# A change to a kernel

A Trainium2 kernel in raw Bass. Each change is traced through the code before it is run; then its result is given, and at the end why.

## The inputs

From the reference program:

~~~python
kernel_name = 'mk_adj_preln_d2_adj_128_7fbbe4'
~~~

The reference program's inputs, by name, type and shape:

~~~text
x: float32 [16, 1024, 128]
adj: float32 [16, 1024, 1024]
nodemask: int32 [16, 1024]
L0_gnn_W0: float32 [128, 128]
L0_gnn_b0: float32 [128]
L0_gnn_W1: float32 [128, 128]
L0_gnn_b1: float32 [128]
L0_gnn_W2: float32 [128, 128]
L0_gnn_b2: float32 [128]
L1_gnn_Wr1: float32 [128, 128]
L1_gnn_Wx1: float32 [128, 128]
L1_gnn_b1: float32 [128]
L1_gnn_g1: float32 [128]
L1_gnn_be1: float32 [128]
L1_gnn_Wr2: float32 [128, 128]
L1_gnn_Wx2: float32 [128, 128]
L1_gnn_b2: float32 [128]
L1_gnn_g2: float32 [128]
L1_gnn_be2: float32 [128]
L1_gnn_Wr3: float32 [128, 128]
L1_gnn_Wx3: float32 [128, 128]
L1_gnn_b3: float32 [128]
L1_gnn_g3: float32 [128]
L1_gnn_be3: float32 [128]
L1_gnn_Wl: float32 [384, 128]
L1_gnn_bl: float32 [128]
~~~

## The kernel

This version passes the check below. Parts that the changes do not touch are left out, as marked.

~~~python
from contextlib import ExitStack
import numpy as np
import concourse.bass as bass
from concourse import mybir
F32 = mybir.dt.float32
F32R = mybir.dt.float32r
F16 = mybir.dt.float16
BF16 = mybir.dt.bfloat16
FP8 = mybir.dt.float8e4
U8 = mybir.dt.uint8
I32 = mybir.dt.int32
ALU = mybir.AluOpType
ACT = mybir.ActivationFunctionType
AXX = mybir.AxisListType.X
G = 16
N = 1024
D = 128
NK = 8
# ... lines 19 to 28 left out
def bc(ap, n):
    return ap.unsqueeze(2).to_broadcast([ap.shape[0], ap.shape[1], n])
def blk(k):
    return slice(k * 128, k * 128 + 128)
def half(j):
    return slice(j * 512, j * 512 + 512)
def flat2(t):
    return t[:].rearrange("p k d -> p (k d)")
def over_rows(row):
    return row.unsqueeze(1).to_broadcast([128, NK, 128])
class Scope:
    def __init__(self, nc, ctx, name, bank=None):
        self.nc, self.ctx, self.name, self.bank, self.taken = nc, ctx, name, bank, 0
    def sb(self, name, shape, dt=F32):
        return self.ctx.enter_context(self.nc.sbuf_tensor(f"{self.name}_{name}", shape, dt))
    def ps(self, name, shape, dt=F32):
        return self.ctx.enter_context(self.nc.psum_tensor(f"{self.name}_{name}", shape, dt))
    def sems(self, names):
        names = names.split()
        if self.bank is None:
            return {n: self.ctx.enter_context(self.nc.semaphore(f"{self.name}_{n}")) for n in names}
        first, self.taken = self.taken, self.taken + len(names)
        assert self.taken <= len(self.bank)
        return dict(zip(names, self.bank[first:]))
# ... lines 53 to 67 left out
def build(nc, A):
    with ExitStack() as top:
        def sb(name, shape, dt=F32):
            return top.enter_context(nc.sbuf_tensor(name, shape, dt))
        C = {}
        C["ident"] = sb("ident", [128, 128])
# ... lines 74 to 80 left out
        C["mf"] = sb("mf", [128, 128])
# ... lines 82 to 84 left out
        S = {}
        for n in ("x1", "z1", "z2", "ag1", "ag2"):
# ... lines 87 to 97 left out
        C["W"] = sb("W", [128, 12, 128])
        C["rows"] = sb("rows", [128, 10, 128])
        C["cols"] = sb("cols", [128, 6])
        C["rdeg"] = sb("rdeg", [128, G, NK])
        C["rho"] = sb("rho", [128, G, NK])
        C["mf2"] = sb("mf2", [128, G * NK])
# ... lines 104 to 109 left out
        C["part"] = [C["adj"][2 + g // NK][:, g % NK, :] for g in range(G)]
        layer1_third(nc, A, C, S)
        final(nc, A, C, S)
def setup(nc, A, C):
    with ExitStack() as ctx:
        P = Scope(nc, ctx, "s", C["bank"][1])
        S = P.sems("mask ident low upper mine fills")
# ... lines 117 to 121 left out
        def pool(e):
            e.memset(C["ident"][:], 0.0).then_inc(S["fills"], 1)
            e.memset(t[:, 0, :], 0.0).then_inc(S["fills"], 1)
            e.wait_ge(S["fills"], 1)
            e.affine_select(out=C["ident"][:], in_=C["ident"][:], compare_op=ALU.not_equal, fill=1.0, base=0,
                            pattern=[[-1, 128]], channel_multiplier=1).then_inc(S["ident"], 1)
# ... lines 128 to 130 left out
            e.wait_ge(S["ident"], 1)
            e.wait_ge(S["low"], 1)
            e.tensor_tensor(t[:, 1, :], t[:, 0, :], C["ident"][:], ALU.add).then_inc(S["upper"], 1)
        def dve(e):
# ... lines 135 to 141 left out
            e.tensor_copy(C["mf"][:], mi[:]).then_inc(S["mine"], 1)
            e.wait_ge(S["mine"], 2)
            e.tensor_scalar(C["mv"][:], C["mf"][:], 0.0, None, ALU.not_equal)
            e.memset(C["two1"][:, 1:2], 1.0)
            e.memset(C["zero1"][:, 1:2], 1.0)
            e.wait_ge(S["ident"], 1)
            e.tensor_copy(C["ident8"][:], C["ident"][:], saturate=False)
# ... lines 149 to 154 left out
def weights(nc, A, C):
    with ExitStack() as ctx:
        P = Scope(nc, ctx, "w")
        S = P.sems("loads")
        def sp(e):
            e.dma_start(C["W"][:], A["W"]).then_inc(S["loads"], 16)
            e.dma_start(C["rows"][:], A["rows"].partition_broadcast(128)).then_inc(S["loads"], 16)
            e.dma_start(C["cols"][:], A["cols"]).then_inc(S["loads"], 16)
            e.wait_ge(S["loads"], 48)
        def dve(e):
            e.memset(C["onesf"][:], 1.0)
            e.tensor_tensor(C["mf2"][:], C["mf"][:], C["mf"][:], ALU.mult)
        run(nc, dve=dve, sp=sp)
def col8(t, g):
    return t[:, g * NK:g * NK + NK]
class DilationPlan:
    def __init__(self, out):
        self.out, self.pend, self.signs = out, [], []
        self.fills, self.filled, self.rows = [(k, i, h) for k in range(NK) for i in range(Q) for h in range(2)], 0, 0
# ... lines 174 to 200 left out
    def rowload(self):
        self.out.append(("row", self.rows))
        self.signs.append(("sign", self.rows))
        self.rows += 1
# ... lines 205 to 249 left out
    at, width = 0.0, sum(s[0] for s in dil.stages)
# ... lines 251 to 302 left out
def layer0(nc, A, C, S):
    with ExitStack() as ctx:
        P = Scope(nc, ctx, "a", C["bank"][0])
        E = P.sems("w xl xld xs tln relu ph hr sq cl nrm rn vn tnh nh nl cos ew agg ev tpost xadd "
                   "bst bag lnsd lnrs lnr " + " ".join(f"adj{i}{k}" for i in range(2) for k in range(NK)))
        T = P.sems("ats0 ats1 at af0 af1 af2 sign low au x ct ru vr sd v8 wd av b1 rw tr kp kps0 kps1")
        W, rows = P.sb("W", [128, 3, 128]), P.sb("rows", [128, 3, 128])
# ... lines 310 to 317 left out
        acc = [P.ps(f"acc{i}", [128, 512]) for i in range(2)]
        cos = [P.ps(f"cos{i}", [128, 512]) for i in range(2)]
        pp = P.ps("pp", [128, NK, 128])
        lnst, lnmv = P.sb("lnst", [128, NK, 6]), P.sb("lnmv", [128, NK, 2])
        lnsd, lnrs = P.sb("lnsd", [128, NK]), P.sb("lnrs", [128, NK])
        ss, s2, s3, rn = (P.sb(n, [128, NK]) for n in ("rnss", "rns2", "rns3", "rnrn"))
# ... lines 324 to 339 left out
        Dp = P.ps("D", [128, 2, 512])
# ... lines 341 to 351 left out
        def sp(e):
            clear(e, C["bank"][1])
            e.dma_start(W[:], A["W"][:, 0:3, :]).then_inc(E["w"], 16)
            e.dma_start(rows[:], A["rows"][0:3, :].partition_broadcast(128)).then_inc(E["w"], 16)
            for kind, *a in plan:
                if kind == "adjload":
# ... lines 358 to 360 left out
                    e.dma_start(adj[g % 2][:, k, :], A["adjT"][g, blk(k), :]).then_inc(E[f"adj{g % 2}{k}"], 16)
                elif kind == "lnload":
# ... lines 363 to 365 left out
                    e.dma_start(flat2(tmp), A["x"][g]).then_inc(E["xl"], 16)
                elif kind == "xfirst":
                    e.dma_start(flat2(xt), A["x"][a[0]]).then_inc(E["xld"], 16)
                elif kind == "xload":
# ... lines 370 to 374 left out
                    e.dma_start(flat2(xt), A["x"][g]).then_inc(E["xld"], 16)
                elif kind == "postb":
                    g = UNITS[a[0]][0]
                    e.wait_ge(E["xadd"], g + 1)
                    e.dma_start(S["x1"][g], flat2(xt)).then_inc(E["xs"], 16)
                elif kind == "fill":
# ... lines 381 to 384 left out
                    e.dma_start(ats[h][:], A["adjT"][quad * Q + i][half(h), blk(k)].rearrange(
                        "(q p) n -> p q n", p=128)).then_inc(T[f"ats{h}"], 16)
                elif kind == "row":
# ... lines 388 to 391 left out
                    e.dma_start(af[r % 3][:], A["adj"][n // NK * Q + i, blk(n % NK), half(j)]).then_inc(
# ... lines 393 to 400 left out
        def pool(e):
            for kind, *a in plan:
                if kind == "fill":
# ... lines 404 to 408 left out
                    e.tensor_scalar(AT[i][:, 4 * h:4 * h + 4, blk(k)].bitcast(U8), ats[h][:], 0.0, ONE8,
                                    ALU.is_gt, ALU.mult).then_inc(T["at"], 1)
        def pe(e):
            def transposes(src, done):
                for k in range(NK):
                    t = e.transpose(pp[:, k, :], src(k), C["ident"][:])
# ... lines 415 to 417 left out
            for kind, *a in plan:
# ... lines 419 to 426 left out
                elif kind == "ha":
# ... lines 428 to 436 left out
                    for k in range(NK):
                        t = e.matmul(pp[:, k, :], hT[g % 2][:, blk(k)], W[:, i, :], start=True, stop=True)
# ... lines 439 to 443 left out
                elif kind == "posta":
# ... lines 445 to 447 left out
                    transposes(lambda k: hT[UNITS[u][0] % 2][:, blk(k)], E["tpost"])
                elif kind == "cos":
# ... lines 450 to 456 left out
                    e.matmul(cos[j][:], n[:, blk(k)], n[:, half(j)], start=True, stop=False)
                    e.matmul(cos[j][:], n[:, blk(k)], m[:, half(j)], start=False, stop=False)
                    e.matmul(cos[j][:], m[:, blk(k)], n[:, half(j)], start=False, stop=True).then_inc(E["cos"], 1)
# ... lines 460 to 467 left out
                elif kind == "first":
# ... lines 469 to 477 left out
                    for q in others:
                        e.matmul(rank(i)[:, 132:134], AT[i][:, q, blk(k)], (C["two1"] if q < k else C["zero1"])[:],
                                 start=(q == others[0]), stop=(q == others[-1]))
                    count(i, AT[i][:, k, blk(k)])
# ... lines 482 to 489 left out
                elif kind == "wide":
# ... lines 491 to 501 left out
                    for q in range(4 * j, 4 * j + 4):
                        t = e.matmul(Dp[:, j, q * 128 - j * 512:512],
                                     Sd[i][K % 2][:] if q == k else AT[i][:, q, blk(k)],
                                     C["UL"][:, 0:512 - (q * 128 - j * 512)], start=(q == 4 * j),
                                     stop=(q == 4 * j + 3), skip_group_check=True)
                    t.then_inc(T["wd"], 1)
                elif kind == "mask":
                    m, = a
                    quad, i, q = m // 32, m % 32 // NK, m % NK
                    for j in range(2):
# ... lines 512 to 516 left out
                        for b in range(4):
                            t = e.matmul(Dp[:, j, blk(b)], R[i][:, 4 * j + b, blk(q)], C["ident8"][:],
                                         start=True, stop=True)
                        t.then_inc(T["tr"], 1)
        def act(e):
            for kind, *a in plan:
# ... lines 523 to 526 left out
                elif kind == "lnc":
# ... lines 528 to 531 left out
                    e.activation(hT[g % 2][:], flat2(pp), ACT.Relu).then_inc(E["relu"], 1)
                elif kind == "hb":
# ... lines 534 to 536 left out
                    for k in range(NK):
                        t = e.activation(tmp[:, k, :], H[:, k, :], ACT.Square, accum_out=ss[:, k:k + 1])
                    t.then_inc(E["sq"], 1)
                elif kind == "hc":
                    u, = a
                    e.wait_ge(E["cl"], u + 1)
                    e.activation(s3[:], s2[:], ACT.Sqrt).then_inc(E["nrm"], 1)
                elif kind == "hf":
# ... lines 545 to 548 left out
                    e.activation(nh[u % 2][:], flat2(pp), ACT.Copy).then_inc(E["nh"], 1)
                elif kind == "evac":
                    u, j = a
                    e.wait_ge(E["agg"], 16 * u + 15 + j)
                    e.activation(hT[u % 2][:, half(j)], acc[j][:],
                                 ACT.Relu if UNITS[u][1] < 2 else ACT.Copy).then_inc(E["ev"], 1)
# ... lines 555 to 562 left out
                elif kind == "rule":
                    n, r = a
                    e.wait_ge(T["ru"], ticks(n, r) + (10 if r == 0 else 9))
                    for i in range(Q):
                        e.activation(vr[:, i, :], rank(i)[:, 0:128], ACT.Abs, bias=sm["b2"][:, i:i + 1],
                                     scale=sm["sc"][:, i:i + 1]).then_inc(T["vr"], 1)
                elif kind == "wide":
# ... lines 570 to 576 left out
                    e.activation(v[c % 3][:], Dp[:, j, :], ACT.Abs,
                                 bias=b1[:, i:i + 1] if j else sm["b"][:, i:i + 1],
                                 scale=sm["sc"][:, i:i + 1]).then_inc(T["av"], 1)
                    if j == 0:
                        if n:
                            e.wait_ge(T["av"], 8 * (n - 1) + 2 * i + 2)
                        e.activation(b1[:, i:i + 1], Dp[:, 0, 511:512], ACT.Identity, bias=sm["b"][:, i:i + 1],
                                     scale=sm["sc"][:, i:i + 1]).then_inc(T["b1"], 1)
        def dve(e):
# ... lines 586 to 588 left out
            for kind, *a in plan:
# ... lines 590 to 613 left out
                elif kind == "hb":
# ... lines 615 to 620 left out
                    e.tensor_tensor(Hr[u % 2][:], pp[:], over_rows(rows[:, UNITS[u][1], :]), ALU.add).then_inc(E["hr"], 1)
                elif kind == "hc":
                    u, = a
                    e.wait_ge(E["sq"], u + 1)
                    e.tensor_scalar(s2[:], ss[:], 1e-24, None, ALU.max).then_inc(E["cl"], 1)
                elif kind == "hd":
                    u, = a
                    e.wait_ge(E["nrm"], u + 1)
                    e.reciprocal(rn[:], s3[:]).then_inc(E["rn"], 1)
                    e.wait_ge(E["rn"], u + 1)
                    e.tensor_tensor(tmp[:], Hr[u % 2][:], bc(rn[:], 128), ALU.mult).then_inc(E["vn"], 1)
                elif kind == "ho":
                    u, = a
                    e.wait_ge(E["nh"], u + 1)
                    e.tensor_tensor(nl[u % 2][:], flat2(pp), nh[u % 2][:].bitcast(F32), ALU.subtract).then_inc(E["nl"], 1)
# ... lines 636 to 648 left out
                elif kind == "start":
# ... lines 650 to 655 left out
                    if k:
                        e.tensor_tensor(AT[i][:, 0:k, blk(k)], AT[i][:, 0:k, blk(k)], R[i][:, 0:k, blk(k)],
# ... lines 658 to 661 left out
                    e.scalar_tensor_tensor(Au[:], ab[:, blk(k)], 0.0, C["tri"][:], ALU.max, ALU.mult,
                                           saturate=False).then_inc(T["au"], 1)
                    e.wait_ge(T["au"], Q * n + i + 1)
                    e.scalar_tensor_tensor(X[i][:], AT[i][:, k, blk(k)], 2.0, Au[:], ALU.mult, ALU.subtract,
# ... lines 666 to 703 left out
                elif kind == "check":
                    n, = a
                    rr = round_of(n, ROUNDS[n % NK] - 1)
                    for i in range(Q):
# ... lines 708 to 712 left out
                        e.scalar_tensor_tensor(v8[:], Sd[i][0][:], 1.0, Sd[i][1][:], ALU.mult, ALU.not_equal,
                                               accum_out=C["flags"][:, c:c + 1], saturate=False).then_inc(T["v8"], 1)
# ... lines 715 to 723 left out
                elif kind == "mask":
# ... lines 725 to 728 left out
                    for j in range(2):
                        e.wait_ge(T["tr"], 2 * m + j + 1)
# ... lines 731 to 733 left out
def changed(nc, C):
    with ExitStack() as ctx:
        P = Scope(nc, ctx, "n")
        S = P.sems("sums total")
        r, ones, ps = P.sb("r", [128, 1]), P.sb("ones", [128, 128]), P.ps("ps", [128, 1])
        def pe(e):
            e.wait_ge(S["sums"], 1)
            e.matmul(ps[:], ones[:], r[:], start=True, stop=True).then_inc(S["total"], 1)
        def dve(e):
            e.memset(ones[:], 1.0)
            e.tensor_reduce(r[:], C["flags"][:], AXX, ALU.add).then_inc(S["sums"], 1)
            e.wait_ge(S["total"], 1)
            e.tensor_copy(C["flag"][:], ps[:])
        run(nc, pe=pe, dve=dve)
    return nc.values_load(C["flag"][0:1, 0:1], min_val=0, max_val=128 * 128 * 128)
def dilate_all(nc, A, C, S):
    with ExitStack() as ctx:
        P = Scope(nc, ctx, "g", C["bank"][1])
        E = P.sems("load at sign low x rank rule vr sd wd av b1 row tr kp")
        mi, mf, mv = P.sb("mi", [128, NK], I32), P.sb("mf", [128, NK]), P.sb("mv", [128, NK])
# ... lines 754 to 760 left out
        Dp = P.ps("D", [128, 2, 512])
# ... lines 762 to 785 left out
        def ranks(e):
            e.activation(vr[:], Dp[:, 0, 0:128], ACT.Abs, bias=sm["b2"][:, 0:1],
                         scale=sm["sc"][:, 0:1]).then_inc(E["vr"], 1)
# ... lines 789 to 791 left out
        with nc.Fori(0, G) as g:
            def graph(t):
                return t[bass.ds(g, 1)]
            def prepare(k):
                def sp(e):
                    if k == 0:
                        e.dma_start(mi[:], A["mask"][:, bass.ds(g * NK, NK)]).then_inc(E["load"], 16)
                    e.dma_start(ats[:], graph(A["adjT"]).rearrange("o n m -> (o n) m")[:, blk(k)].rearrange(
                        "(q p) n -> p q n", p=128)).then_inc(E["load"], 16)
                    e.dma_start(af[:], graph(A["adj"]).rearrange("o n m -> (o n) m")[blk(k), :]).then_inc(E["load"], 16)
                    e.wait_ge(E["load"], 48 if k == 0 else 32)
                def pool(e):
                    e.wait_ge(E["load"], 48 if k == 0 else 32)
                    e.tensor_scalar(AT[:, :, blk(k)].bitcast(U8), ats[:], 0.0, ONE8, ALU.is_gt,
# ... lines 806 to 809 left out
                def dve(e):
                    if k == 0:
                        e.wait_ge(E["load"], 48)
                        e.tensor_copy(mf[:], mi[:]).then_inc(E["low"], 1)
                        e.wait_ge(E["low"], 1)
                        e.tensor_scalar(mv[:], mf[:], 0.0, None, ALU.not_equal)
                stage(act=act, dve=dve, pool=pool, sp=sp)
            def start(k):
                others = [q for q in range(NK) if q != k]
                def pe(e):
                    e.wait_ge(E["low"], 1)
                    for q in others:
                        e.matmul(Dp[:, 0, 132:134], AT[:, q, blk(k)], (C["two1"] if q < k else C["zero1"])[:],
                                 start=(q == others[0]), stop=(q == others[-1]))
                    e.matmul(Dp[:, 0, 0:129], AT[:, k, blk(k)], C["U2"][:, 0:129], start=True,
# ... lines 825 to 829 left out
                def dve(e):
                    if k:
                        e.tensor_tensor(AT[:, 0:k, blk(k)], AT[:, 0:k, blk(k)], R[:, 0:k, blk(k)], ALU.is_gt,
                                        saturate=False)
                    e.scalar_tensor_tensor(Au[:], Ab[:, blk(k)], 0.0, C["tri"][:], ALU.max, ALU.mult,
                                           saturate=False).then_inc(E["low"], 1)
                    e.wait_ge(E["low"], 1)
                    e.scalar_tensor_tensor(X[:], AT[:, k, blk(k)], 2.0, Au[:], ALU.mult, ALU.subtract,
# ... lines 838 to 855 left out
            def wide(k):
                def pe(e):
                    for j in range(2):
                        for q in range(4 * j, 4 * j + 4):
                            t = e.matmul(Dp[:, j, q * 128 - j * 512:512], Sd[:] if q == k else AT[:, q, blk(k)],
                                         C["UL"][:, 0:512 - (q * 128 - j * 512)], start=(q == 4 * j),
                                         stop=(q == 4 * j + 3), skip_group_check=True)
                        t.then_inc(E["wd"], 1)
                def act(e):
                    e.wait_ge(E["wd"], 1)
                    e.activation(b1[:], Dp[:, 0, 511:512], ACT.Identity, bias=sm["b"][:, 0:1],
                                 scale=sm["sc"][:, 0:1]).then_inc(E["b1"], 1)
                    e.activation(v[:, half(0)], Dp[:, 0, :], ACT.Abs, bias=sm["b"][:, 0:1],
                                 scale=sm["sc"][:, 0:1]).then_inc(E["av"], 1)
                    e.wait_ge(E["wd"], 2)
                    e.wait_ge(E["b1"], 1)
                    e.activation(v[:, half(1)], Dp[:, 1, :], ACT.Abs, bias=b1[:, 0:1],
                                 scale=sm["sc"][:, 0:1]).then_inc(E["av"], 1)
                def dve(e):
                    for j in range(2):
                        e.wait_ge(E["av"], j + 1)
                        e.scalar_tensor_tensor(R[:, k, half(j)], v[:, half(j)], sm["sf"][:, 0:1], Ab[:, half(j)],
                                               ALU.not_equal, ALU.is_lt, saturate=False).then_inc(E["row"], 1)
                stage(pe=pe, act=act, dve=dve)
            def mask(q):
                def pe(e):
                    for j in range(2):
                        for b in range(4):
                            t = e.matmul(Dp[:, j, blk(b)], R[:, 4 * j + b, blk(q)], C["ident8"][:], start=True, stop=True)
                        t.then_inc(E["tr"], 1)
                def dve(e):
                    for j in range(2):
                        e.wait_ge(E["tr"], j + 1)
                        e.scalar_tensor_tensor(kp[:, half(j)], Dp[:, j, :], 0.5, R[:, q, half(j)], ALU.is_lt,
                                               ALU.is_gt, saturate=False).then_inc(E["kp"], 1)
                def sp(e):
                    e.wait_ge(E["kp"], 2)
                    e.dma_start(graph(S["keep"])[:, q].rearrange("o p n -> (o p) n"),
                                kp[:].bitcast(U8)).then_inc(E["load"], 16)
                    e.wait_ge(E["load"], 16)
                stage(pe=pe, dve=dve, sp=sp)
            for k in range(NK):
                prepare(k)
                start(k)
                with nc.Fori(0, 127):
                    again(k)
                wide(k)
            for q in range(NK):
                mask(q)
def adj_rows(A, g):
    return A["adjT"][g].rearrange("(k p) n -> p k n", p=128)
# ... lines 907 to 913 stand in the diff
            e.wait_ge(E["f_tb"], 1)
            e.matmul(pv[:], tb[:], C["W"][:, w, :], start=True, stop=True).then_inc(E["f_pv"], 1)
    def act(e):
        e.wait_ge(E["f_ag"], 1)
        e.activation(sd[:], ag[:, 1:2], ACT.Sqrt, bias=C["eps"][:, 0:1]).then_inc(E["f_sd"], 1)
    def dve(e, stats_done, count):
        e.wait_ge(stats_done, count)
        e.bn_aggr(ag[:], stats[:].rearrange("p a b -> p (a b)")).then_inc(E["f_ag"], 1)
        e.wait_ge(E["f_sd"], 1)
        e.reciprocal(rs[:], sd[:]).then_inc(E["f_rs"], 1)
        e.wait_ge(E["f_rs"], 1)
        e.tensor_tensor(s, rs[:], C["cols"][:, 2 * (l - 1):2 * l - 1], ALU.mult).then_inc(E["f_s"], 1)
        e.wait_ge(E["f_s"], 1)
        e.tensor_tensor(ms[:], ag[:, 0:1], s, ALU.mult).then_inc(E["f_ms"], 1)
        e.wait_ge(E["f_ms"], 1)
        e.tensor_tensor(t, C["cols"][:, 2 * l - 1:2 * l], ms[:], ALU.subtract).then_inc(E["f_t"], 1)
        if l < 3:
            e.wait_ge(E["f_t"], 1)
            e.tensor_scalar(tb[:], C["onesf"][:], t, None, ALU.mult).then_inc(E["f_tb"], 1)
            e.wait_ge(E["f_pv"], 1)
            e.tensor_copy(C["rows"][:, 6, :], pv[:])
            e.tensor_scalar(C["W"][:, w, :], C["W"][:, w, :], s, None, ALU.mult)
    return pe, act, dve
def layer1_first(nc, A, C, S):
    with ExitStack() as ctx:
        P = Scope(nc, ctx, "b", C["bank"][1])
        E = P.sems("x0 x1 kp0 kp1 " + " ".join(f"adj{s}{c}" for s in range(3) for c in range(4))
                   + " bst bag lnsd lnrs lnr hr mk ds ag ev th hT tz zt bs zst0 zst1 a1st dgp dgm dgr dgc"
                   " pr1 pr2 c f sq cl nrm rn rm zr")
        adj = C["adj"]
        kp = [P.sb(f"kp{i}", [128, NK, N], FP8) for i in range(2)]
        x = [P.sb(f"x{i}", [128, NK, 128]) for i in range(2)]
        h = [P.sb(f"h{i}", [128, NK, 128]) for i in range(2)]
        o = [P.sb(f"o{i}", [128, NK, 128]) for i in range(2)]
        z = [P.sb(f"z{i}", [128, NK, 128]) for i in range(2)]
        zT = [P.sb(f"zT{i}", [128, N]) for i in range(2)]
# ... lines 950 to 954 left out
        ss, s2, s3, rn, rm = (P.sb(n, [128, NK]) for n in ("rnss", "rns2", "rns3", "rnrn", "rm"))
        stats = P.sb("stats", [128, 2 * G, 6])
        acc = [P.ps(f"acc{i}", [128, 512]) for i in range(2)]
        p1, p2 = P.ps("p1", [128, NK, 128]), P.ps("p2", [128, NK, 128])
        dp = P.ps("dp", [128, NK])
# ... lines 960 to 964 left out
        def sp(e):
            def load(n):
                if n > 1:
                    e.wait_ge(E["hr"], n - 1)
                e.dma_start(flat2(x[n % 2]), S["x1"][ORDER[n]]).then_inc(E[f"x{n % 2}"], 16)
# ... lines 970 to 984 left out
            for n in range(1, G + 1):
                m = n - 1
                e.wait_ge(E["zt"], m + 1)
                e.dma_start(S["z1"][ORDER[m]], zT[m % 2][:]).then_inc(E[f"zst{m % 2}"], 16)
# ... lines 989 to 995 left out
        def pe(e):
# ... lines 997 to 1006 left out
            for n in range(G + 1):
                if n < G:
# ... lines 1009 to 1012 left out
                    for k in range(NK):
                        t = e.transpose(p1[:, k, :], h[n % 2][:, k, :], C["ident"][:])
                    t.then_inc(E["th"], 1)
                if n:
                    m = n - 1
                    e.wait_ge(E["zr"], m + 1)
                    e.wait_ge(E["c"], m + 1)
                    for k in range(NK):
                        t = e.transpose(p2[:, k, :], z[m % 2][:, k, :], C["ident"][:])
                    t.then_inc(E["tz"], 1)
                    agg(m, z[m % 2], use_z(m))
                if n < G:
# ... lines 1025 to 1027 left out
                    for k in range(NK):
                        t = e.matmul(dp[:, k:k + 1], dsum[n % 2][:, blk(k)], C["onesf"][:, 0:1], start=True, stop=True)
# ... lines 1030 to 1032 left out
                    for k in range(NK):
                        t = e.matmul(p1[:, k, :], aT[:, blk(k)], C["W"][:, 3, :], start=True, stop=True)
                    t.then_inc(E["pr1"], 1)
                    if n:
                        e.wait_ge(E["zt"], n)
                    for k in range(NK):
                        t = e.matmul(p2[:, k, :], hT[:, blk(k)], C["W"][:, 4, :], start=True, stop=True)
                    t.then_inc(E["pr2"], 1)
            fold_pe(e)
        def act(e):
# ... lines 1043 to 1050 left out
            for n in range(G + 1):
                if n < G:
                    if n:
                        e.wait_ge(E["pr1"], n)
                    for j in range(2):
                        e.wait_ge(E["ag"], 2 * use_h(n) + j + 1)
                        e.activation(aT[:, half(j)], acc[j][:], ACT.Copy).then_inc(E["ev"], 1)
                    e.wait_ge(E["th"], n + 1)
                    if n:
                        e.wait_ge(E["pr2"], n)
                    e.activation(hT[:], flat2(p1), ACT.Copy).then_inc(E["hT"], 1)
                if n + 1 < G:
                    ln(n + 1)
                if n:
                    m = n - 1
                    e.wait_ge(E["tz"], m + 1)
                    if m > 1:
                        e.wait_ge(E["bs"], 2 * (m - 1))
                        e.wait_ge(E[f"zst{m % 2}"], 16 * (m // 2))
                    e.activation(zT[m % 2][:], flat2(p2), ACT.Copy).then_inc(E["zt"], 1)
                    if m:
                        e.wait_ge(E["a1st"], 16 * m)
                    for j in range(2):
                        e.wait_ge(E["ag"], 2 * use_z(m) + j + 1)
                        e.activation(a1[:, half(j)], acc[j][:], ACT.Copy).then_inc(E["ev"], 1)
                if n < G:
                    if n > 1:
                        e.wait_ge(E["ag"], 2 * use_z(n - 2) + 2)
                    for k in range(NK):
                        e.wait_ge(E["f"], 8 * n + k + 1)
                        t = e.activation(z[n % 2][:, k, :], o[n % 2][:, k, :], ACT.Square, accum_out=ss[:, k:k + 1])
                    t.then_inc(E["sq"], 1)
                    e.wait_ge(E["cl"], n + 1)
                    e.activation(s3[:], s2[:], ACT.Sqrt).then_inc(E["nrm"], 1)
                    e.wait_ge(E["rm"], n + 1)
                    for k in range(NK):
                        t = e.activation(z[n % 2][:, k, :], o[n % 2][:, k, :], ACT.Relu, scale=rm[:, k:k + 1])
                    t.then_inc(E["zr"], 1)
            fold_act(e)
        def dve(e):
# ... lines 1091 to 1111 left out
            for n in range(G + 1):
                if n + 1 < G:
                    prep(n + 1)
                if n:
                    m = n - 1
                    e.wait_ge(E["zt"], m + 1)
                    for j in range(2):
                        e.bn_stats(stats[:, 2 * m + j, :], zT[m % 2][:, half(j)]).then_inc(E["bs"], 1)
                if n < G:
# ... lines 1121 to 1126 left out
                    e.reciprocal(C["rdeg"][:, g, :], dg[:]).then_inc(E["dgr"], 1)
                    e.wait_ge(E["dgr"], n + 1)
                    e.tensor_tensor(C["rho"][:, g, :], dp[:], C["rdeg"][:, g, :], ALU.mult).then_inc(E["dgc"], 1)
                    e.wait_ge(E["pr2"], n + 1)
                    if n > 1:
                        e.wait_ge(E["zr"], n - 1)
                    e.tensor_tensor(o[n % 2][:], p2[:], over_rows(C["rows"][:, 3, :]), ALU.add).then_inc(E["c"], 1)
                    e.wait_ge(E["pr1"], n + 1)
                    e.wait_ge(E["c"], n + 1)
                    for k in range(NK):
                        e.scalar_tensor_tensor(o[n % 2][:, k, :], p1[:, k, :], C["rdeg"][:, g, k:k + 1],
                                               o[n % 2][:, k, :], ALU.mult, ALU.add).then_inc(E["f"], 1)
                    e.wait_ge(E["sq"], n + 1)
                    e.tensor_scalar(s2[:], ss[:], 1e-24, None, ALU.max).then_inc(E["cl"], 1)
                    e.wait_ge(E["nrm"], n + 1)
                    if n:
                        e.wait_ge(E["zr"], n)
                    e.reciprocal(rn[:], s3[:]).then_inc(E["rn"], 1)
                    e.wait_ge(E["rn"], n + 1)
                    e.tensor_tensor(rm[:], rn[:], col8(C["mf"], g), ALU.mult).then_inc(E["rm"], 1)
            fold_dve(e, E["bs"], 2 * G)
# ... lines 1148 to 1159 left out
def layer1_second(nc, A, C, S):
    with ExitStack() as ctx:
        P = Scope(nc, ctx, "c2", C["bank"][0])
        E = P.sems("zi0 zi1 zi2 ai0 ai1 ai2 kp0 kp1 kp2 " + " ".join(f"adj{s}{c}" for s in range(3) for c in range(4))
                   + " na mkd mkp ag ev tz zt bs zst0 zst1 a2st0 a2st1 pr1 pr2 c f f2 sq cl nrm rn rm zr")
# ... lines 1165 to 1168 left out
        zT = [P.sb(f"zT{i}", [128, N]) for i in range(2)]
        zi = [P.sb(f"zi{i}", [128, N]) for i in range(3)]
        ai = [P.sb(f"ai{i}", [128, N]) for i in range(3)]
        a2 = [P.sb(f"a2{i}", [128, N]) for i in range(2)]
        ss, s2, s3, rn, rm = (P.sb(n, [128, NK]) for n in ("rnss", "rns2", "rns3", "rnrn", "rm"))
        stats = P.sb("stats", [128, 2 * G, 6])
        acc = [P.ps(f"acc{i}", [128, 512]) for i in range(2)]
        p1, p2 = P.ps("p1", [128, NK, 128]), P.ps("p2", [128, NK, 128])
# ... lines 1177 to 1182 left out
        def sp(e):
            def load(p):
                s, g = slot(p), graph(p)
                if p > 2:
                    e.wait_ge(E["pr2"], p - 2)
                e.dma_start(zi[s][:], S["z1"][g]).then_inc(E[f"zi{s}"], 16)
                if p > 2:
                    e.wait_ge(E["pr1"], p - 2)
                e.dma_start(ai[s][:], S["ag1"][g]).then_inc(E[f"ai{s}"], 16)
# ... lines 1192 to 1203 left out
            for p in range(G + 1):
                if p:
                    m = p - 1
                    e.wait_ge(E["zt"], m + 1)
                    e.dma_start(S["z2"][graph(m)], zT[m % 2][:]).then_inc(E[f"zst{m % 2}"], 16)
# ... lines 1209 to 1215 left out
        def pe(e):
            for p in range(G + 1):
                m = p - 1
                if p:
                    e.wait_ge(E["zr"], m + 1)
                    e.wait_ge(E["c"], m + 1)
                    for k in range(NK):
                        t = e.transpose(p2[:, k, :], z[m % 2][:, k, :], C["ident"][:])
                    t.then_inc(E["tz"], 1)
                if p < G:
                    e.wait_ge(E[f"ai{slot(p)}"], 16 * (p // 3 + 1))
                    if p:
                        e.wait_ge(E["f"], 8 * p)
                    for k in range(NK):
                        t = e.matmul(p1[:, k, :], ai[slot(p)][:, blk(k)], C["W"][:, 5, :], start=True, stop=True)
                    t.then_inc(E["pr1"], 1)
                    e.wait_ge(E["na"], p + 1)
                    if p:
                        e.wait_ge(E["zt"], p)
                    for k in range(NK):
                        t = e.matmul(p2[:, k, :], zi[slot(p)][:, blk(k)], C["W"][:, 6, :], start=True, stop=True)
                    t.then_inc(E["pr2"], 1)
# ... lines 1238 to 1250 left out
        def act(e):
            def norm(p):
                e.wait_ge(E[f"zi{slot(p)}"], 16 * (p // 3 + 1))
                e.activation(zi[slot(p)][:], zi[slot(p)][:], ACT.Identity, bias=C["t"][:, 0:1],
                             scale=C["s"][:, 0:1]).then_inc(E["na"], 1)
            norm(0)
            for p in range(G + 1):
                m = p - 1
                if p:
                    e.wait_ge(E["tz"], m + 1)
                    if m > 1:
                        e.wait_ge(E["bs"], 2 * (m - 1))
                        e.wait_ge(E[f"zst{m % 2}"], 16 * (m // 2))
                    e.activation(zT[m % 2][:], flat2(p2), ACT.Copy).then_inc(E["zt"], 1)
                if p < G:
                    if p > 1:
                        e.wait_ge(E["ag"], 2 * (p - 1))
                    for k in range(NK):
                        e.wait_ge(E["f2"], 8 * p + k + 1)
                        t = e.activation(z[p % 2][:, k, :], o[p % 2][:, k, :], ACT.Square, accum_out=ss[:, k:k + 1])
                    t.then_inc(E["sq"], 1)
                    e.wait_ge(E["cl"], p + 1)
                    e.activation(s3[:], s2[:], ACT.Sqrt).then_inc(E["nrm"], 1)
                    e.wait_ge(E["rm"], p + 1)
                    for k in range(NK):
                        t = e.activation(z[p % 2][:, k, :], o[p % 2][:, k, :], ACT.Relu, scale=rm[:, k:k + 1])
                    t.then_inc(E["zr"], 1)
                for j in range(2):
# ... lines 1279 to 1284 left out
                    if p:
                        e.activation(a2[m % 2][:, half(j)], acc[j][:], ACT.Copy).then_inc(E["ev"], 1)
            fold_act(e)
        def dve(e):
            for p in range(G + 1):
                m = p - 1
                if p:
                    e.wait_ge(E["zt"], m + 1)
                    for j in range(2):
                        e.bn_stats(stats[:, 2 * m + j, :], zT[m % 2][:, half(j)]).then_inc(E["bs"], 1)
                if p < G:
                    g, ob = graph(p), o[p % 2]
                    e.wait_ge(E["pr2"], p + 1)
                    if p > 1:
                        e.wait_ge(E["zr"], p - 1)
                    e.tensor_tensor(ob[:], p2[:], over_rows(C["rows"][:, 4, :]), ALU.add).then_inc(E["c"], 1)
                    e.wait_ge(E["pr1"], p + 1)
                    e.wait_ge(E["c"], p + 1)
                    for k in range(NK):
                        e.scalar_tensor_tensor(ob[:, k, :], p1[:, k, :], C["rdeg"][:, g, k:k + 1], ob[:, k, :],
                                               ALU.mult, ALU.add).then_inc(E["f"], 1)
                    for k in range(NK):
                        e.wait_ge(E["f"], 8 * p + k + 1)
                        e.scalar_tensor_tensor(ob[:, k, :], C["rows"][:, 6, :], C["rho"][:, g, k:k + 1], ob[:, k, :],
                                               ALU.mult, ALU.add).then_inc(E["f2"], 1)
                    e.wait_ge(E["sq"], p + 1)
                    e.tensor_scalar(s2[:], ss[:], 1e-24, None, ALU.max).then_inc(E["cl"], 1)
                    e.wait_ge(E["nrm"], p + 1)
                    if p:
                        e.wait_ge(E["zr"], p)
                    e.reciprocal(rn[:], s3[:]).then_inc(E["rn"], 1)
                    e.wait_ge(E["rn"], p + 1)
                    e.tensor_tensor(rm[:], rn[:], col8(C["mf"], g), ALU.mult).then_inc(E["rm"], 1)
                    if p > 2:
                        s = slot(p)
                        e.wait_ge(E[f"kp{s}"], 16 * (p // 3))
                        for q in range(HALF):
                            if q % 2 == 0:
                                e.wait_ge(E[f"adj{s}{q // 2}"], 16 * (p // 3))
                            e.tensor_tensor(adj[s][:, q, :], adj[s][:, q, :], kp[s][:, q, :], ALU.mult).then_inc(E["mkd"], 1)
            fold_dve(e, E["bs"], 2 * G)
        def pool(e):
            for p in range(3, G):
                s = slot(p)
                e.wait_ge(E[f"kp{s}"], 16 * (p // 3))
                for q in range(HALF, NK):
                    if q % 2 == 0:
                        e.wait_ge(E[f"adj{s}{q // 2}"], 16 * (p // 3))
                    e.tensor_tensor(adj[s][:, q, :], adj[s][:, q, :], kp[s][:, q, :], ALU.mult).then_inc(E["mkp"], 1)
        run(nc, pe, act, dve, pool, sp)
# ... lines 1335 to 1353 stand in the diff
                s, i = n % 3, n % 2
                if n == 2:
                    clear(e, C["bank"][0])
                if n > 2:
                    e.wait_ge(E["py"], n - 2)
                e.dma_start(zi[s][:], S["z2"][n]).then_inc(E[f"zi{s}"], 16)
                e.dma_start(ai[s][:], S["ag2"][n]).then_inc(E[f"ai{s}"], 16)
                if n > 1:
                    e.wait_ge(E["py"], n - 1)
# ... lines 1363 to 1429 stand in the diff
            def moments(m):
# ... lines 1431 to 1461 stand in the diff
            def norm(n):
                e.wait_ge(E[f"zi{n % 3}"], 16 * (n // 3 + 1))
                e.tensor_scalar(zi[n % 3][:], zi[n % 3][:], C["s"][:, 1:2], C["t"][:, 1:2], ALU.mult,
                                ALU.add).then_inc(E["nz"], 1)
                e.wait_ge(E[f"yi{n % 2}"], 16 * (n // 2 + 1))
                e.tensor_scalar(yi[n % 2][:], yi[n % 2][:], C["s"][:, 0:1], C["t"][:, 0:1], ALU.mult,
                                ALU.add).then_inc(E["ny"], 1)
            norm(0)
# ... lines 1470 to 1483 stand in the diff
        P = Scope(nc, ctx, "f", C["bank"][0])
        E = P.sems("h p add out")
        pp = [P.ps(f"p{i}", [128, NK, 128]) for i in range(4)]
        def sp(e):
            for g in range(G):
                e.wait_ge(E["add"], g + 1)
                e.dma_start(A["out"][g], C["part"][g]).then_inc(E["out"], 16)
            e.wait_ge(E["out"], 16 * G)
        def pe(e):
            for g in range(G):
                e.wait_ge(E["h"], g + 1)
                if g > 3:
                    e.wait_ge(E["add"], g - 3)
                for k in range(NK):
                    t = e.matmul(pp[g % 4][:, k, :], C["z3"][g][:, blk(k)], C["W"][:, 11, :], start=True, stop=True)
                t.then_inc(E["p"], 1)
        def act(e):
            for g in range(G):
                e.activation(C["z3"][g], C["z3"][g], ACT.Identity, bias=C["t"][:, 2:3],
                             scale=C["s"][:, 2:3]).then_inc(E["h"], 1)
        def dve(e):
            for g in range(G):
                e.wait_ge(E["p"], g + 1)
                for k in range(NK):
                    t = e.scalar_tensor_tensor(C["part"][g][:, blk(k)], pp[g % 4][:, k, :],
                                               C["mf2"][:, g * NK + k:g * NK + k + 1], C["part"][g][:, blk(k)],
                                               ALU.mult, ALU.add)
                t.then_inc(E["add"], 1)
        run(nc, pe=pe, act=act, dve=dve, sp=sp)
def kernel(**inputs):
    import concourse.bacc as bacc
    from concourse.bass_utils import run_bass_kernel_spmd as run
    I = {k: np.asarray(v) for k, v in inputs.items()}
    adj = np.ascontiguousarray(I["adj"])
    arrays = {
        "x": np.ascontiguousarray(I["x"].reshape(G, NK, 128, D).transpose(0, 2, 1, 3).reshape(G, 128, N)),
# ... lines 1520 to 1524 left out
    W = [I["L0_gnn_W0"], I["L0_gnn_W1"], I["L0_gnn_W2"], I["L1_gnn_Wr1"], I["L1_gnn_Wx1"], I["L1_gnn_Wr2"],
         I["L1_gnn_Wx2"], I["L1_gnn_Wr3"], I["L1_gnn_Wx3"], wl[0:128], wl[128:256], wl[256:384]]
    arrays["W"] = np.ascontiguousarray(np.stack(W, 1))
    z = np.zeros(128, np.float32)
    arrays["rows"] = np.ascontiguousarray(np.stack([
# ... lines 1530 to 1543 left out
~~~

## The check

Each version is built for the chip and then run in the instruction-level simulator with its race detector on. The run must end, and the outputs must be finite and agree with the reference within bounds. A version can fail by a data race, a semaphore race, a deadlock, NaN or inf, wrong values, a read of memory that it has not written, or a refusal by the build. The simulator fills memory that was never written with NaN and refuses most reads of bytes that still belong to an earlier tile.

## Change 1, to the kernel above

~~~diff
--- before.py
+++ after.py
@@ -907,7 +907,7 @@
 def fold(P, C, stats, l):
     E = P.sems("f_ag f_sd f_rs f_s f_ms f_t f_tb f_pv")
     ag, sd, rs, ms = P.sb("ag", [128, 2]), P.sb("bsd", [128, 1]), P.sb("brs", [128, 1]), P.sb("bms", [128, 1])
-    tb, pv = P.sb("btb", [128, 128]), P.ps("pv", [128, 128])
+    tb, pv = (P.sb("btb", [128, 128]), P.ps("pv", [128, 128])) if l < 3 else (None, None)
     s, t, w = C["s"][:, l - 1:l], C["t"][:, l - 1:l], 3 + 2 * l
     def pe(e):
         if l < 3:
@@ -1335,19 +1335,20 @@
 def layer1_third(nc, A, C, S):
     with ExitStack() as ctx:
         P = Scope(nc, ctx, "c3", C["bank"][1])
-        E = P.sems("zi0 zi1 zi2 ai0 ai1 ai2 yi0 yi1 xi0 xi1 nz ny tz zt bs pr1 pr2 py c f f2 sq cl nrm rn rm zr yy"
-                   " pb px part")
+        E = P.sems("zi0 zi1 zi2 ai0 ai1 ai2 yi0 yi1 xi0 xi1 nz ny tz zt bs pr1 pr2 py f sq cl nrm rn rm zr"
+                   " pb tb px out kbias krow ones tr rho")
         zT, part = C["z3"], [p.rearrange("p (k d) -> p k d", d=128) for p in C["part"]]
         o = [P.sb(f"o{i}", [128, NK, 128]) for i in range(2)]
         z = [P.sb(f"z{i}", [128, NK, 128]) for i in range(2)]
-        yy = P.sb("yy", [128, NK, 128])
+        tb = P.sb("tb", [128, NK, 128])
         yi = [P.sb(f"yi{i}", [128, N]) for i in range(2)]
-        xi = [P.sb(f"xi{i}", [128, NK, 128]) for i in range(2)]
         zi = [P.sb(f"zi{i}", [128, N]) for i in range(3)]
         ai = [P.sb(f"ai{i}", [128, N]) for i in range(3)]
+        rhoT = [P.sb(f"rhoT{i}", [NK + 1, 128]) for i in range(2)]
+        krow = P.sb("krow", [NK + 1, NK, 128])
         ss, s2, s3, rn, rm = (P.sb(n, [128, NK]) for n in ("rnss", "rns2", "rns3", "rnrn", "rm"))
         stats = P.sb("stats", [128, 2 * G, 6])
-        p1, p2, py = (P.ps(n, [128, NK, 128]) for n in ("p1", "p2", "py"))
+        p1, p2, py, pt = (P.ps(n, [128, NK, 128]) for n in ("p1", "p2", "py", "pt"))
         fold_pe, fold_act, fold_dve = fold(P, C, stats, 3)
         def sp(e):
             for n in range(G):
@@ -1363,67 +1364,85 @@
                 e.dma_start(yi[i][:], S["z1"][n]).then_inc(E[f"yi{i}"], 16)
                 if n > 1:
                     e.wait_ge(E["px"], n - 1)
-                e.dma_start(flat2(xi[i]), S["x1"][n]).then_inc(E[f"xi{i}"], 16)
+                e.dma_start(C["part"][n], S["x1"][n]).then_inc(E[f"xi{i}"], 16)
         def pe(e):
             def turn(m):
                 e.wait_ge(E["zr"], m + 1)
+                e.wait_ge(E["rho"], min(m + 3, G))
                 for k in range(NK):
-                    t = e.transpose(p2[:, k, :], z[m % 2][:, k, :], C["ident"][:])
+                    t = e.transpose(pt[:, k, :], z[m % 2][:, k, :], C["ident"][:])
                 t.then_inc(E["tz"], 1)
+            def turn_rho(n):
+                if n > 1:
+                    e.wait_ge(E["zt"], n - 1)
+                elif n:
+                    e.wait_ge(E["rho"], n)
+                e.transpose(pt[0:NK, 0, :], C["rho"][:, n, :], C["ident"][:]).then_inc(E["tr"], 1)
+            turn_rho(0)
             for n in range(G):
                 s = n % 3
                 e.wait_ge(E["nz"], n + 1)
-                if n == 1:
-                    e.wait_ge(E["c"], 1)
-                elif n > 1:
-                    e.wait_ge(E["zt"], n - 1)
-                for k in range(NK):
-                    t = e.matmul(p2[:, k, :], zi[s][:, blk(k)], C["W"][:, 8, :], start=True, stop=True)
-                t.then_inc(E["pr2"], 1)
-                e.wait_ge(E[f"ai{s}"], 16 * (n // 3 + 1))
                 if n:
                     e.wait_ge(E["f"], 8 * n)
                 for k in range(NK):
+                    e.matmul(p2[:, k, :], zi[s][:, blk(k)], C["W"][:, 8, :], start=True, stop=False,
+                             skip_group_check=True)
+                e.wait_ge(E["rho"], n + 1)
+                e.wait_ge(E["krow"], 1)
+                for j in range(2):
+                    t = e.matmul(p2[:, 4 * j:4 * j + 4, :].rearrange("p k d -> p (k d)"), rhoT[n % 2][:],
+                                 krow[:, 4 * j:4 * j + 4, :].rearrange("p k d -> p (k d)"), start=False, stop=True,
+                                 skip_group_check=True)
+                t.then_inc(E["pr2"], 1)
+                e.wait_ge(E[f"ai{s}"], 16 * (n // 3 + 1))
+                for k in range(NK):
                     t = e.matmul(p1[:, k, :], ai[s][:, blk(k)], C["W"][:, 7, :], start=True, stop=True)
                 t.then_inc(E["pr1"], 1)
-                if n:
-                    e.wait_ge(E["c"], n + 1)
-                    turn(n - 1)
+                if n + 1 < G:
+                    turn_rho(n + 1)
                 e.wait_ge(E["ny"], n + 1)
                 if n:
-                    e.wait_ge(E["yy"], n)
+                    e.wait_ge(E["out"], n)
                 for k in range(NK):
                     e.matmul(py[:, k, :], yi[n % 2][:, blk(k)], C["W"][:, 9, :], start=True, stop=False,
                              skip_group_check=True)
                     t = e.matmul(py[:, k, :], zi[s][:, blk(k)], C["W"][:, 10, :], start=False, stop=True,
                                  skip_group_check=True)
                 t.then_inc(E["py"], 1)
+                if n:
+                    turn(n - 1)
             turn(G - 1)
             fold_pe(e)
         def act(e):
             def turn(m):
                 e.wait_ge(E["tz"], m + 1)
-                e.activation(zT[m], flat2(p2), ACT.Copy).then_inc(E["zt"], 1)
+                e.activation(zT[m], flat2(pt), ACT.Copy).then_inc(E["zt"], 1)
+            def rho(n):
+                e.wait_ge(E["tr"], n + 1)
+                if n == 0:
+                    e.wait_ge(E["ones"], 1)
+                if n > 1:
+                    e.wait_ge(E["pr2"], n - 1)
+                e.activation(rhoT[n % 2][0:NK, :], pt[0:NK, 0, :], ACT.Copy).then_inc(E["rho"], 1)
+            rho(0)
             for n in range(G):
                 zb, ob = z[n % 2], o[n % 2]
+                if n + 1 < G:
+                    rho(n + 1)
+                if n > 1:
+                    e.wait_ge(E["tz"], n - 1)
+                for k in range(NK):
+                    e.wait_ge(E["f"], 8 * n + k + 1)
+                    t = e.activation(zb[:, k, :], ob[:, k, :], ACT.Square, accum_out=ss[:, k:k + 1])
+                t.then_inc(E["sq"], 1)
                 if n:
                     turn(n - 1)
-                for k in range(NK):
-                    e.wait_ge(E["f2"], 8 * n + k + 1)
-                    t = e.activation(zb[:, k, :], ob[:, k, :], ACT.Square, accum_out=ss[:, k:k + 1])
-                t.then_inc(E["sq"], 1)
                 e.wait_ge(E["cl"], n + 1)
                 e.activation(s3[:], s2[:], ACT.Sqrt).then_inc(E["nrm"], 1)
                 e.wait_ge(E["rm"], n + 1)
                 for k in range(NK):
                     t = e.activation(zb[:, k, :], ob[:, k, :], ACT.Relu, scale=rm[:, k:k + 1])
                 t.then_inc(E["zr"], 1)
-                e.wait_ge(E["py"], n + 1)
-                if n:
-                    e.wait_ge(E["part"], n)
-                for k in range(NK):
-                    t = e.activation(yy[:, k, :], py[:, k, :], ACT.Copy, scale=C["mf2"][:, n * NK + k:n * NK + k + 1])
-                t.then_inc(E["yy"], 1)
             turn(G - 1)
             fold_act(e)
         def dve(e):
@@ -1431,31 +1450,38 @@
                 e.wait_ge(E["zt"], m + 1)
                 for j in range(2):
                     e.bn_stats(stats[:, 2 * m + j, :], zT[m][:, half(j)]).then_inc(E["bs"], 1)
+            for i in range(2):
+                t = e.memset(rhoT[i][:], 1.0)
+            t.then_inc(E["ones"], 1)
+            e.tensor_copy(krow[:], C["rows"][0:NK + 1, 5, :].unsqueeze(1).to_broadcast([NK + 1, NK, 128])).then_inc(
+                E["kbias"], 1)
+            e.wait_ge(E["kbias"], 1)
+            e.tensor_tensor(krow[0:NK], C["rows"][0:NK, 6, :].unsqueeze(1).to_broadcast([NK, NK, 128]),
+                            bc(C["ident"][0:NK, 0:NK], 128), ALU.mult).then_inc(E["krow"], 1)
             for n in range(G):
                 ob = o[n % 2]
-                e.wait_ge(E["pr2"], n + 1)
+                e.wait_ge(E["pr1"], n + 1)
                 if n > 1:
                     e.wait_ge(E["zr"], n - 1)
-                e.tensor_tensor(ob[:], p2[:], over_rows(C["rows"][:, 5, :]), ALU.add).then_inc(E["c"], 1)
-                e.wait_ge(E["pr1"], n + 1)
-                e.wait_ge(E["c"], n + 1)
                 for k in range(NK):
-                    e.scalar_tensor_tensor(ob[:, k, :], p1[:, k, :], C["rdeg"][:, n, k:k + 1], ob[:, k, :],
+                    e.scalar_tensor_tensor(ob[:, k, :], p1[:, k, :], C["rdeg"][:, n, k:k + 1], p2[:, k, :],
                                            ALU.mult, ALU.add).then_inc(E["f"], 1)
-                for k in range(NK):
-                    e.wait_ge(E["f"], 8 * n + k + 1)
-                    e.scalar_tensor_tensor(ob[:, k, :], C["rows"][:, 6, :], C["rho"][:, n, k:k + 1], ob[:, k, :],
-                                           ALU.mult, ALU.add).then_inc(E["f2"], 1)
+                e.wait_ge(E["sq"], n + 1)
+                e.tensor_scalar(s2[:], ss[:], 1e-24, None, ALU.max).then_inc(E["cl"], 1)
                 if n:
                     moments(n - 1)
-                e.wait_ge(E["sq"], n + 1)
-                e.tensor_scalar(s2[:], ss[:], 1e-24, None, ALU.max).then_inc(E["cl"], 1)
                 e.wait_ge(E["nrm"], n + 1)
                 if n:
                     e.wait_ge(E["zr"], n)
                 e.reciprocal(rn[:], s3[:]).then_inc(E["rn"], 1)
                 e.wait_ge(E["rn"], n + 1)
                 e.tensor_tensor(rm[:], rn[:], col8(C["mf"], n), ALU.mult).then_inc(E["rm"], 1)
+                e.wait_ge(E["py"], n + 1)
+                e.wait_ge(E["px"], n + 1)
+                for k in range(NK):
+                    t = e.scalar_tensor_tensor(part[n][:, k, :], py[:, k, :], C["mf2"][:, n * NK + k:n * NK + k + 1],
+                                               part[n][:, k, :], ALU.mult, ALU.add)
+                t.then_inc(E["out"], 1)
             moments(G - 1)
             fold_dve(e, E["bs"], 2 * G)
         def pool(e):
@@ -1470,14 +1496,13 @@
             for n in range(G):
                 if n + 1 < G:
                     norm(n + 1)
-                e.tensor_tensor(part[n], over_rows(C["rows"][:, 9, :]), bc(col8(C["mf"], n), 128),
-                                ALU.mult).then_inc(E["pb"], 1)
-                e.wait_ge(E["pb"], n + 1)
+                if n:
+                    e.wait_ge(E["px"], n)
+                e.tensor_tensor(tb[:], over_rows(C["rows"][:, 9, :]), bc(col8(C["mf"], n), 128),
+                                ALU.mult).then_inc(E["tb"], 1)
+                e.wait_ge(E["tb"], n + 1)
                 e.wait_ge(E[f"xi{n % 2}"], 16 * (n // 2 + 1))
-                e.tensor_tensor(part[n], part[n], xi[n % 2][:], ALU.add).then_inc(E["px"], 1)
-                e.wait_ge(E["px"], n + 1)
-                e.wait_ge(E["yy"], n + 1)
-                e.tensor_tensor(part[n], part[n], yy[:], ALU.add).then_inc(E["part"], 1)
+                e.tensor_tensor(part[n], part[n], tb[:], ALU.add).then_inc(E["px"], 1)
         run(nc, pe, act, dve, pool, sp)
 def final(nc, A, C, S):
     with ExitStack() as ctx:
~~~

### Trace

1. Hunks in order.
 - `fold`: `btb` and `pv` are allocated only for `l < 3`.
 - Third layer, declarations: semaphores `c f2 yy part` go and `tb out kbias krow ones tr rho` come. `yy` and `xi` go. `tb`, two `rhoT` [9,128] and `krow` [9,8,128] come. PSUM `pt` joins `p1 p2 py`.
 - `sp`: the x1 load now lands in `C["part"][n]`.
 - `pe`: `turn` writes `pt` and waits `rho`. `turn_rho` transposes a column block of `C["rho"]` into `pt[0:NK, 0, :]`. `p2` gains a K=9 accumulating matmul. `turn(n - 1)` moves to the end of the trip.
 - `act`: `rho(n)` copies `pt` into `rhoT`, and the `yy` scaling goes.
 - `dve`: setup of `rhoT` and `krow`. `f` reads `p1` and `p2` directly, and the final `part` update moves here.
 - `pool`: `tb` is built, then added to `part[n]`.

2. Space. Each of `p1 p2 py pt` is 8*128*4 = 4096 bytes per partition, so 2 banks. Four make 8 banks, which is all of PSUM. `pv` would have been a ninth, but `if l < 3 else (None, None)` removes it, and `fold`'s uses of `tb` and `pv` sit under `if l < 3`. SBUF loses 12 KiB plus 512 bytes and gains 4 + 1 + 4 KiB, so it shrinks.

3. Semaphore count. The new list holds 34 names, plus 8 from `fold`, so 42. `layer1_first` takes 56 from the same `C["bank"][1]`, so the assertion holds.

4. The x1 load into `part`. The pool waits `E[f"xi{n % 2}"]` at 16*(n//2+1) before adding `tb`, and DVE waits `px` at n+1 before it touches `part[n]`. Load n is held by `px` >= n-1, so the pool has already consumed load n-2 on that semaphore. Reuse of `tb` is held by `e.wait_ge(E["px"], n)`. This path is ordered.

5. Setup of `rhoT` and `krow`. Does row 8 of `rhoT` hold ones before PE reads it? DVE memsets both tiles and increments `ones`; `rho(0)` waits for it, and PE waits `rho`. `krow` is copied, `kbias` is awaited, rows 0 to 7 are replaced by the diagonal of row 6, and PE waits `krow`. Row 8 keeps rows[5]. Start partitions are all 0. These reads have writers.

6. PE trip 0. `turn_rho(0)` takes neither branch and writes `pt`; `tr` becomes 1. ACT `rho(0)` gives `rho` = 1. The `p2` matmuls run, then the waits `rho` >= 1 and `krow` >= 1 pass; `pr2` = 1 and `pr1` = 1 follow. `turn_rho(1)` takes `elif n: e.wait_ge(E["rho"], n)`, satisfied, so `tr` = 2. Then `py` = 1. There is no `turn`, since n is 0.

7. ACT trip 0. `rho(1)` waits `tr` >= 2 and gives `rho` = 2. Squares, root and ReLU follow with DVE's `f`, `cl` and `rm`; `zr` = 1. DVE then finishes `out` = 1. None of these waits needs `zt`.

8. PE trip 1. `nz` >= 2 and `f` >= 8 pass, `rho` >= 2 passes, and `pr2` and `pr1` become 2. Then `turn_rho(2)` runs, and with argument 2 it executes `if n > 1: e.wait_ge(E["zt"], n - 1)`, which is `zt` >= 1. Who raises `zt` to 1? Only ACT's `turn(0)`: `e.wait_ge(E["tz"], m + 1)` then the copy with `.then_inc(E["zt"], 1)`. `tz` = 1 comes only from PE's `turn(0)`.

9. Where is PE's `turn(0)` issued? At `if n: turn(n - 1)`, now placed after the `py` matmuls at the end of trip 1. That is behind `turn_rho(2)` on the same PE stream. PE therefore waits for a transpose it has not reached. The old `turn(n - 1)` in the middle of the trip has been removed, so no other call supplies it.

10. Can ACT break the ring? ACT trip 1 begins with `rho(2)`, which does `e.wait_ge(E["tr"], 3)`. `tr` = 3 belongs to the same blocked `turn_rho(2)`, so ACT stops there, before its own `turn(0)`. DVE finishes `f` for trip 1, since `pr1` is 2, then waits `sq` >= 2, which ACT never posts. The ring closes on printed lines alone. Could `zt` start nonzero? The scope relies on a cleared bank, and the clearing lines for it are left out, but the same counting from zero is assumed by every wait here, `e.wait_ge(E["tz"], m + 1)` included.

11. A middle trip has the same off-by-one: in trip n the latest issued transpose is `turn(n - 2)`, so at most `zt` = n-1 is possible, while `turn_rho(n + 1)` asks for n.

12. The `p2` accumulation. Blocks k = 0..3 share one bank, each with `start=True, stop=False`. The Trainium skill's PSUM page says `first_mm` clears the written bits of the whole 2 KiB bank on the quadrants written. After k = 3 only its columns have the bit, so the `start=False` K=9 matmul overwrites blocks 0 to 2 instead of adding. The same holds for blocks 4 to 6 in the other bank. That would give wrong values, seen only if the run ended.

13. The `f` instruction takes `p1[:, k, :]` and `p2[:, k, :]`, two PSUM tensor inputs. The PSUM page allows one and says the second reads as zeros without an error. That too is a value fault, though a builder check that refuses it is possible; the Trainium skill does not say there is one.

14. Ranking. Steps 12 and 13 corrupt values that are compared only after the run, while the ring of steps 8 to 10 stops it in trip 1 on every schedule. A build refusal over the two PSUM inputs would come earlier but rests on an unseen check. The forecast is a deadlock: PE at `zt` >= 1 and ACT at `tr` >= 3.

Verdict before the run: it deadlocks (chance of passing: 2 in 100).

### Result

The version was refused by the build.

~~~text
AssertionError: scalar_tensor_tensor: in0 and in1 cannot both be in PSUM; an instruction reads at most one non-scalar input from PSUM (copy one to SBUF first)
  line 111, in build: layer1_third(nc, A, C, S)
  line 1506, in layer1_third: run(nc, pe, act, dve, pool, sp)
  line 60, in run: block.vector(dve)
  line 1467, in dve: e.scalar_tensor_tensor(ob[:, k, :], p1[:, k, :], C["rdeg"][:, n, k:k + 1], p2[:, k, :],
~~~

## Trying a fix

Step 13 found it: the message's in0 and in1 are `p1[:, k, :]` and `p2[:, k, :]`. One must pass through SBUF, so `ob` is seeded from `p2`. Steps 8 to 11's `zt` ring and step 12's cleared bits wait behind it and are mended too.

~~~diff
--- before.py
+++ after.py
@@ -1337,5 +1337,5 @@
         P = Scope(nc, ctx, "c3", C["bank"][1])
         E = P.sems("zi0 zi1 zi2 ai0 ai1 ai2 yi0 yi1 xi0 xi1 nz ny tz zt bs pr1 pr2 py f sq cl nrm rn rm zr"
-                   " pb tb px out kbias krow ones tr rho")
+                   " pb tb px out kbias krow ones tr rho c")
         zT, part = C["z3"], [p.rearrange("p (k d) -> p k d", d=128) for p in C["part"]]
         o = [P.sb(f"o{i}", [128, NK, 128]) for i in range(2)]
@@ -1374,6 +1374,6 @@
                 t.then_inc(E["tz"], 1)
             def turn_rho(n):
-                if n > 1:
-                    e.wait_ge(E["zt"], n - 1)
+                if n > 2:
+                    e.wait_ge(E["zt"], n - 2)
                 elif n:
                     e.wait_ge(E["rho"], n)
@@ -1385,12 +1385,12 @@
                 if n:
                     e.wait_ge(E["f"], 8 * n)
-                for k in range(NK):
-                    e.matmul(p2[:, k, :], zi[s][:, blk(k)], C["W"][:, 8, :], start=True, stop=False,
-                             skip_group_check=True)
                 e.wait_ge(E["rho"], n + 1)
                 e.wait_ge(E["krow"], 1)
                 for j in range(2):
-                    t = e.matmul(p2[:, 4 * j:4 * j + 4, :].rearrange("p k d -> p (k d)"), rhoT[n % 2][:],
-                                 krow[:, 4 * j:4 * j + 4, :].rearrange("p k d -> p (k d)"), start=False, stop=True,
+                    e.matmul(p2[:, 4 * j:4 * j + 4, :].rearrange("p k d -> p (k d)"), rhoT[n % 2][:],
+                             krow[:, 4 * j:4 * j + 4, :].rearrange("p k d -> p (k d)"), start=True, stop=False,
+                             skip_group_check=True)
+                for k in range(NK):
+                    t = e.matmul(p2[:, k, :], zi[s][:, blk(k)], C["W"][:, 8, :], start=False, stop=(k % 4 == 3),
                                  skip_group_check=True)
                 t.then_inc(E["pr2"], 1)
@@ -1461,9 +1461,12 @@
             for n in range(G):
                 ob = o[n % 2]
-                e.wait_ge(E["pr1"], n + 1)
+                e.wait_ge(E["pr2"], n + 1)
                 if n > 1:
                     e.wait_ge(E["zr"], n - 1)
+                e.tensor_copy(ob[:], p2[:]).then_inc(E["c"], 1)
+                e.wait_ge(E["pr1"], n + 1)
+                e.wait_ge(E["c"], n + 1)
                 for k in range(NK):
-                    e.scalar_tensor_tensor(ob[:, k, :], p1[:, k, :], C["rdeg"][:, n, k:k + 1], p2[:, k, :],
+                    e.scalar_tensor_tensor(ob[:, k, :], p1[:, k, :], C["rdeg"][:, n, k:k + 1], ob[:, k, :],
                                            ALU.mult, ALU.add).then_inc(E["f"], 1)
                 e.wait_ge(E["sq"], n + 1)
~~~

Each `f` now reads one PSUM tensor. `turn_rho(n)` asks only for `turn(n - 3)`'s copy, so `tr` reaches 3 in trip 1. The K=9 matmul starts each whole bank and eight `zi` matmuls add to it. The count rises to 43 of at least 56 names; no space is added. The main risk is a left-out line, such as the dtype of `C["adj"]` under the x1 load, or an unseen builder rule on the K=9 operands. Chance of passing: 84 in 100.

The patched version passed the check.

The run confirms that the build accepts the patched version and that it passes in the simulator; it was not run on a chip. It cures the operand fault. "eight `zi` matmuls add to it" is false of one bank: four add to each. Given up are the direct read of `p2` and the `zi` matmuls ahead of the `rho` and `krow` waits. ACT could make the copy instead. No run tested the `zt` or bank hunks alone.

## Why change 1 failed

The operand rule is the PSUM page's, and the builder enforces it: a VectorE instruction may take at most one tensor input from PSUM; a pointer scalar does not count.

In the starting kernel, `e.tensor_tensor(ob[:], p2[:], over_rows(C["rows"][:, 5, :]), ALU.add)` moved `p2` into SBUF before the sum was formed. The change folded that bias into a matmul and deleted the move with it.

On a chip. The build refuses this version, so no program exists and nothing reaches a chip.

The trace in hindsight. Step 13 found the right line and rule, then filed it as "a value fault"; step 14 set it below the deadlock because a refusal "rests on an unseen check". The assumption was that a rule on operands is enforced only if the check is printed. The two `P.ps` tensors in one instruction were enough to break the operand rule, and the build runs before any semaphore is counted.

The ring of steps 8 to 11 follows from the printed lines but was never run: the refusal came first. The patched version lacks it, since `e.wait_ge(E["zt"], n - 2)` under `if n > 2:` asks one trip less. The shorter wait still protects `pt`: the last `turn` that PE issues before `turn_rho(n)` is `turn(n - 3)`, and `zt` at n - 2 means that ACT has copied its result out.

Step 12's lost sums were not run either. In the patched version each 512-column K=9 matmul goes first with `start=True`, and the four blocks of its bank add with `start=False`.

To carry over. When a change fuses away the VectorE op that moved a matmul result into SBUF, list the memory of each tensor input of the VectorE op that now reads it: two from PSUM break the operand rule. Rank such a fault ahead of any deadlock or wrong sum, because the build meets it first.
